# A change to a kernel

A Trainium2 kernel in Tile for eight cores. Each change is traced through the code before it is run; then its result is given, and at the end why.

## The inputs

From the reference program:

~~~python
kernel_name = 'mk_prb_d2_jaxref_r8_b97779'
~~~

The reference program's inputs, by name, type and shape, before any split over the cores:

~~~text
L0_attn_x: bfloat16 [2, 1024, 256]
L0_attn_Wq: bfloat16 [256, 256]
L0_attn_Wk: bfloat16 [256, 256]
L0_attn_Wv: bfloat16 [256, 256]
L0_attn_Wp: bfloat16 [256, 256]
L0_attn_bp: bfloat16 [256]
L0_ffn_W_fc: bfloat16 [1024, 256]
L0_ffn_W_proj: bfloat16 [256, 1024]
L1_attn_wq_a: bfloat16 [192, 256]
L1_attn_q_a_ln_w: bfloat16 [192]
L1_attn_wq_b: bfloat16 [3072, 192]
L1_attn_wkv_a: bfloat16 [128, 256]
L1_attn_kv_a_ln_w: bfloat16 [64]
L1_attn_wkv_b: bfloat16 [4096, 64]
L1_attn_wo: bfloat16 [256, 2048]
L1_ffn_w1: bfloat16 [704, 256]
L1_ffn_w2: bfloat16 [704, 256]
L1_ffn_w3: bfloat16 [256, 704]
~~~

## The kernel

This version passes the check below. Parts that the changes do not touch are left out, as marked.

~~~python
import numpy as np
import ml_dtypes
import concourse.bass as bass
from concourse import mybir, masks
CORES = ("core_a", "core_b", "hbm")
G = [list(range(8))]
L0_SHIFT = 50.0
L1_SHIFT = 0.0
# ... lines 9 to 15 stand in the diff
        "L0_attn_x": (None, CORES, None),
        "L0_attn_Wp": (None, None),
        "L0_ffn_W_fc": (CORES, None),
        "L0_ffn_W_proj": (None, CORES),
        "L1_attn_wq_a": (CORES, None),
        "L1_attn_wkv_a": (CORES, None),
        "L1_attn_wq_b": (CORES, None),
        "L1_attn_wkv_b": (CORES, None),
# ... lines 24 to 28 left out
def rope_tables():
    inv = 1.0 / 10000.0 ** (np.arange(0, 64, 2, dtype=np.float32) / 64)
    f = np.arange(1024, dtype=np.float32)[:, None] * inv[None, :]
    emb = np.concatenate([f, f], axis=-1)
    return np.cos(emb), np.sin(emb)
def core_table():
    cos, sin = rope_tables()
    tab = np.zeros((8, 128, 658), np.float32)
    ji = np.arange(128)
    for r in range(8):
        pos = 128 * (ji // 16) + 16 * r + ji % 16
        tab[r, :, 0:128] = np.tile(cos[pos].T, (2, 1))
        tab[r, :, 128:256] = np.tile(sin[pos].T, (2, 1))
        tab[r, :, 256:320] = cos[pos]
        s = sin[pos].copy()
        s[:, :32] *= -1.0
        tab[r, :, 320:384] = s
        key = np.arange(128)
# ... lines 47 to 53 stand in the diff
    m = np.zeros((64, 128), np.float32)
    for d in range(32):
        m[2 * d, d] = 1.0
        m[2 * d + 1, 32 + d] = 1.0
        m[2 * d + 1, 64 + d] = -1.0
        m[2 * d, 96 + d] = 1.0
    return m.astype(ml_dtypes.bfloat16)
def kernel(tc, ins, outs):
    nc = tc.nc
    dt = mybir.dt.bfloat16
    f32 = mybir.dt.float32
    A = mybir.ActivationFunctionType
    ALU = mybir.AluOpType
    AX = mybir.AxisListType
    out = outs[0]
    V, S, P, T = nc.vector, nc.scalar, nc.gpsimd, nc.tensor
    tab_d = nc.inline_tensor(core_table(), name="core_tab")
# ... lines 71 to 77 stand in the diff
            tc.psum_pool(name="psG", bufs=2) as psG, tc.manual_schedule():
        made = {}
        def tile(shape, name, dtype=dt):
            if name not in made:
                made[name] = sb.tile(shape, dtype, name=name)
            return made[name]
        def gps(shape, dtype=f32):
            return psG.tile(shape, dtype, name="g")
        def bcast(dst, src, pattern, kind="repeat", **kw):
            with tc.collective(replica_groups=G, shared_outs=[dst], sems=1) as cc:
                inc = cc.remote_dma_broadcast_einops(dst, src, remote_sem=cc.sems[0], **{kind: pattern}, **kw)
                cc.wait_inc(cc.sems[0], inc, acquire=[dst])
        def load(eng, shape, name, src):
            t = tile(shape, name)
            eng.dma_start(out=t[:], in_=src)
# ... lines 93 to 98 left out
        ident = load(S, [128, 128], "ident", tab_d[0, :, 530:658])
# ... lines 100 to 113 left out
        tri = load(nc.sync, [128, 128], "tri", tab_d[0, :, 402:530])
# ... lines 115 to 122 left out
        tab = load(nc.sync, [128, 402], "tab", tab_d[bass.ds(pid, 1), :, 0:402].rearrange("o p f -> (o p) f"))
        negh = tile([128, 4], "negh", f32)
        P.memset(negh[:], -0.5)
# ... lines 126 to 129 left out
        heat_ps = psA.tile([128, 512], f32, name="acc")
        quiet = []
        def heat(n, spare=None):
            for _ in range(0 if quiet else n):
                T.matmul(heat_ps[:] if spare is None else spare[:, 0], hot[:, 0:128], hot[:], start=True, stop=True)
        heat(5)
        shift0 = tile([128, 1], "shift0", f32)
        V.memset(shift0[:], -L0_SHIFT)
        sh1 = tile([128, 1], "sh1", f32)
        V.memset(sh1[:], -L1_SHIFT)
        warm = tile([128, 1], "warm", f32)
        S.activation(warm[:], shift0[:], A.Exp)
# ... lines 142 to 145 left out
        def rsqrt(out_, in_):
            P.tensor_tensor(out_, in_, negh[0:in_.shape[0], 0:in_.shape[1]], ALU.pow)
        def ln_stats(x, nm):
            st = tile([128, 2, 6], nm + "st", f32)
            mv = tile([128, 2, 2], nm + "mv", f32)
            rs = tile([128, 2], nm + "rs", f32)
            for b in range(2):
                V.bn_stats(st[:, b], x[:, b])
            for b in range(2):
                V.bn_aggr(mv[:, b], st[:, b])
            V.tensor_scalar(rs[:], mv[:, :, 1], 1e-5, None, ALU.add)
            rsqrt(rs[:], rs[:])
            return mv, rs
        def ln_apply(x, y, mv, rs):
            for b in range(2):
                V.tensor_scalar(y[:, b], x[:, b], mv[:, b, 0:1], rs[:, b:b + 1], ALU.subtract, ALU.mult)
        def layernorm(x, y, nm):
            ln_apply(x, y, *ln_stats(x, nm))
        def transpose2(y, yT):
            ps = gps([128, 2, 256], dt)
            for kc in range(2):
                for b in range(2):
                    T.transpose(ps[:, kc, 128 * b:128 * b + 128], y[:, b, 128 * kc:128 * kc + 128], ident[:])
            V.tensor_copy(yT[:], ps[:])
        xm = tile([128, 2, 256], "xm")
        bcast(xm[:].rearrange("p b e -> p (b e)"), x_own[:].rearrange("p b e -> p (b e)"), "R (S i) f -> S (R i) f", "rearrange")
# ... lines 172 to 189 left out
        def ternary(w, n, q, nm):
# ... lines 191 to 197 left out
            V.tensor_reduce(sc[:], wv, axis=AX.X, op=ALU.add, apply_absolute_value=True)
            V.tensor_scalar(scb[:], sc[:], 1.0 / 64, None, ALU.mult)
            V.tensor_scalar(scb[:], scb[:], 1e-8, None, ALU.max)
            V.tensor_scalar(th[:, 0], scb[:], 0.5, None, ALU.mult)
            V.tensor_scalar(th[:, 1], scb[:], -0.5, None, ALU.mult)
            yield
            V.tensor_tensor(gv[:, 0], wv, th[:, 0].unsqueeze(2).to_broadcast(b3), ALU.is_gt)
            V.tensor_tensor(gv[:, 1], wv, th[:, 1].unsqueeze(2).to_broadcast(b3), ALU.is_lt)
            yield
            V.tensor_tensor(gv[:, 2], gv[:, 0], gv[:, 1], ALU.subtract)
            V.tensor_tensor(q.rearrange("p (n k) -> p n k", k=64), gv[:, 2], scb[:].unsqueeze(2).to_broadcast(b3), ALU.mult)
            yield
        def transposed(dst, blocks, eng):
            ps = gps([128, 2, 256], dt)
            for kc in range(2):
                for o in range(2):
                    T.transpose(ps[:, kc, 128 * o:128 * o + 128], blocks(kc, o), ident[:])
            if eng is S:
                S.activation(dst, ps[:], A.Copy)
            else:
                V.tensor_copy(dst, ps[:])
        xT0 = tile([128, 2, 256], "xT0")
        transposed(xT0[:], lambda kc, o: x_own[:, o, 128 * kc:128 * kc + 128], V)
        mv0, rs0 = ln_stats(x_own, "ln0")
        heat(1)
        wT = tile([128, 2, 3, 256], "wT")
        def weightT(i):
            transposed(wT[:, :, i], lambda kc, o: wqkv[:, i, o, 128 * kc:128 * kc + 128], S)
# ... lines 226 to 232 stand in the diff
            V.tensor_scalar(tmp, sums, SUM_LO, None, ALU.is_ge)
            V.scalar_tensor_tensor(tmp, sums, SUM_HI, tmp, ALU.is_le, ALU.mult, accum_out=okc[:, col:col + 1])
        weightT(0)
        weightT(1)
        pkq = psS.tile([128, 2, 512], f32, name="S")
        pcs = psS.tile([128, 2, 512], f32, name="S")
        cs = tile([128, 3, 256], "cs")
        for kc in range(2):
            T.matmul(pcs[:, 0], ones[:], wT[:, kc, 0:2], start=(kc == 0), stop=(kc == 1))
        S.activation(cs[:, 0:2], pcs[:, 0].rearrange("p (k o) -> p k o", k=2), A.Copy)
# ... lines 243 to 246 left out
        for _ in ternary(wfc[:], 4, wfq[:], "tf"):
            pass
        tern = ternary(wpj[:].rearrange("p c e -> p (c e)"), 4, wpq[:], "tp")
        nmr = tile([128, 2], "nmr", f32)
        V.scalar_tensor_tensor(nmr[:], mv0[:, :, 0], -1.0, rs0[:], ALU.mult, ALU.mult)
# ... lines 252 to 257 left out
        def centred(dst, src, b, i):
            V.scalar_tensor_tensor(dst, j16(src), rs0[:, b:b + 1], j16(tb[:, b, i]), ALU.mult, ALU.add)
        for b in range(2):
            V.tensor_scalar(tb[:, b, 0:2], cs[:, 0:2], nmr[:, b:b + 1], None, ALU.mult)
            centred(kf[:, b], pkq[:, b, 0:256], b, 0)
            S.activation(ktk[:, b, :, 0:16], kf[:, b], A.Copy)
            P.tensor_tensor(ktk[:, b, :, 16:32], kf[:, b], ktk[:, b, :, 0:16], ALU.subtract)
            centred(qtk[:, b, :, 0:16], pkq[:, b, 256:512], b, 1)
            S.activation(qtk[:, b, :, 16:32], qtk[:, b, :, 0:16], A.Copy)
        pv = psG.tile([128, 2, 256], f32, name="g")
        pcv = psS.tile([128, 2, 512], f32, name="S")
        for kc in range(2):
            T.matmul(pcv[:, 0, 0:256], ones[:], wT[:, kc, 2], start=(kc == 0), stop=(kc == 1))
        S.activation(cs[:, 2], pcv[:, 0, 0:256], A.Copy)
# ... lines 272 to 277 left out
        def heads(src, dst, eng):
            ps = psS.tile([128, 16, 64], dt, name="S")
            for b in range(2):
                for j in range(16):
                    for hh in range(2):
                        h = 2 * b + hh
                        T.transpose(ps[32 * h:32 * h + 32, j], src[64 * hh:64 * hh + 64, b, j, :],
                                    ident[64 * hh:64 * hh + 64, 64 * hh:64 * hh + 64])
            dv = dst[:].rearrange("p (t j) -> p j t", j=16)
            S.activation(dv[:, 0:8], ps[:, 0:8], A.Copy)
            V.tensor_copy(dv[:, 8:16], ps[:, 8:16])
        qwf = tile([96, 2], "qwf", f32)
        P.tensor_copy(qwf[:], qw[:])
        def prep_out():
            transposed(woT[:], lambda hd, oc: wo[:, oc, 128 * hd:128 * hd + 128], S)
            ps = gps([128, 2, 40], dt)
            for k in range(2):
                T.transpose(ps[:, k], wqkva[:, 128 * k:128 * k + 128], ident[0:40, 0:40])
            S.activation(packB[:], ps[:].rearrange("p k m -> p (k m)"), A.Copy)
        def prep_q(ck):
            ps = gps([96, 384])
            for hd in range(2):
                T.matmul(ps[:, 64 - 64 * hd:128 - 64 * hd], wqbn[:, hd, 96 * ck:96 * ck + 96], wkvb[:, hd, 0, :], start=True, stop=True)
            for hd in range(2):
                T.matmul(ps[:, 128:384].rearrange("p (k h c) -> p k h c", k=2, h=2)[:, :, hd, :],
                         wqbp[:, hd, 96 * ck:96 * ck + 96], perm[:].rearrange("p (k c) -> p k c", k=2), start=True, stop=True)
            S.activation(packD[0:96, 256 + 384 * ck:256 + 384 * ck + 384], ps[:], A.Copy, scale=qwf[:, ck:ck + 1])
        next(tern)
        heads(qtk, QT, S)
        heads(ktk, KT, V)
        for b in range(2):
            V.tensor_scalar(tb[:, b, 2], cs[:, 2], nmr[:, b:b + 1], None, ALU.mult)
# ... lines 310 to 312 left out
        for _ in tern:
            pass
        for ck in range(2):
            prep_q(ck)
        ps = gps([128, 256])
        for hd in range(2):
            T.matmul(ps[64 * hd:64 * hd + 64, :], wkvb[:, hd, 1, :], woT[:, hd, :], start=True, stop=True)
        S.activation(packD[:, 0:256], ps[:], A.Copy)
        for half in range(2):
            ps = gps([128, 4, 128], dt)
            for k in range(4):
                T.transpose(ps[:, k], VT[:, 512 * half + 128 * k:512 * half + 128 * k + 128], ident[:])
            V.tensor_copy(Vt[:, 4 * half:4 * half + 4].rearrange("p k h d -> p k (h d)"), ps[:])
        ps = gps([128, 4, 128], dt)
        for k in range(2):
            T.transpose(ps[:, k], wfq[:, 128 * k:128 * k + 128], ident[:])
            T.transpose(ps[:, 2 + k], wpq[:, 128 * k:128 * k + 128], ident[:])
        S.activation(packA[:], ps[:].rearrange("p a b -> p (a b)"), A.Copy)
        gather = tc.collective(replica_groups=G, shared_outs=[allB[:], allA[:], allD[:], gall[:]], sems=4)
        cc = gather.__enter__()
        def share(k, dst, src):
            inc = cc.remote_dma_broadcast_einops(dst, src, remote_sem=cc.sems[k], repeat="R p f -> S p R f")
# ... lines 335 to 347 left out
        def bg_gsum():
            V.memset(gsum[:], 0.0)
            V.memset(ones32[:], 1.0)
            V.tensor_reduce(gsum[0:88, 0:2], w12[:], axis=AX.X, op=ALU.add, apply_absolute_value=True)
            V.tensor_reduce(gsum[0:32, 2:3], w3[:], axis=AX.X, op=ALU.add, apply_absolute_value=True)
# ... lines 353 to 363 left out
        def bg_gs1():
            V.tensor_reduce(gs1[:], gall[:].rearrange("p r k -> p k r"), axis=AX.X, op=ALU.add)
        def bg_gth():
            ps = gps([128, 4])
            T.matmul(ps[:], ones32[:], gs1[:], start=True, stop=True)
            V.tensor_scalar(gth[:, 0], ps[:, 0:3], 1.0 / (704 * 256), 1e-8, ALU.mult, ALU.add)
            V.tensor_scalar(gth[:, 1], gth[:, 0], -0.5, None, ALU.mult)
            V.tensor_scalar(gth[:, 0], gth[:, 0], 0.5, None, ALU.mult)
        def bg_w12():
            for i in range(2):
                V.tensor_scalar(w12g[:, i], w12[:, i], gth[0:88, 1, i:i + 1], None, ALU.is_lt)
                V.scalar_tensor_tensor(w12q[:, i], w12[:, i], gth[0:88, 0, i:i + 1], w12g[:, i], ALU.is_gt, ALU.subtract)
        def bg_w3():
            V.tensor_scalar(w3g[:], w3[:], gth[0:32, 1, 2:3], 0.5, ALU.is_lt, ALU.mult)
            V.tensor_scalar(w3q[:], w3[:], gth[0:32, 0, 2:3], 0.5, ALU.is_gt, ALU.mult)
            V.tensor_tensor(w3q[:], w3q[:], w3g[:], ALU.subtract)
        def bg_packW():
            ps = gps([128, 352], dt)
            for i in range(2):
                for kc in range(2):
                    T.transpose(ps[:, 176 * i + 88 * kc:176 * i + 88 * kc + 88], w12q[:, i, 128 * kc:128 * kc + 128], ident[0:88, 0:88])
            V.tensor_copy(packW[:].rearrange("p k m -> p (k m)"), ps[:])
        def bg_packC():
            ps = gps([128, 192], dt)
            for k in range(6):
                n = 128 if k < 5 else 64
                T.transpose(ps[0:n, 32 * k:32 * k + 32], w3q[:, 128 * k:128 * k + n], ident[0:32, 0:32])
            V.tensor_copy(packC[:, 0:160], ps[:, 0:160])
            V.tensor_copy(packC[0:64, 160:192], ps[0:64, 160:192])
        def bg_shareC():
            with tc.collective(replica_groups=G, shared_outs=[allC1[:], allC2[:]], sems=1) as cc:
                inc = 0
                for k in range(4):
                    inc += cc.remote_dma_broadcast_einops(allC1[:, k], packW[:, k], remote_sem=cc.sems[0], repeat="R p f -> S p R f")
                inc += cc.remote_dma_broadcast_einops(allC2[:].rearrange("p r k m -> p r (k m)"), packC[:], remote_sem=cc.sems[0], repeat="R p f -> S p R f")
                cc.wait_inc(cc.sems[0], inc, acquire=[allC1[:], allC2[:]])
        def bg_hid(r2):
            ps = gps([128, 2, 256])
            for u in range(2):
                r = 2 * r2 + u
                for kc in range(2):
                    T.matmul(ps[:, u], allA[:, r, 128 * kc:128 * kc + 128], xnmT[:, kc, :], start=(kc == 0), stop=(kc == 1))
            sl = slice(2 * r2, 2 * r2 + 2)
            hr = wk.tile([128, 2, 256], dt, name="hr")
            V.tensor_scalar(hr[:], ps[:], 0.0, None, ALU.max)
            V.tensor_tensor(h2[:, sl], hr[:], hr[:], ALU.mult)
        def bg_gram():
            ps = gps([128, 2, 128])
# ... lines 412 to 416 left out
            for b in range(2):
                V.scalar_tensor_tensor(gj[:], ps[:, b], 1.0 / 1024, ident[:], ALU.mult, ALU.mult, accum_out=fr[:, b:b + 1])
            V.tensor_scalar(fr[:], fr[:], F32_EPS, None, ALU.add)
            rsqrt(fr[:], fr[:])
        def bg_proj(b):
            if b == 0:
                hold["proj"] = gps([128, 2, 256])
            ps = hold["proj"]
            for r in range(8):
                T.matmul(ps[:, b], h2[:, r, 128 * b:128 * b + 128], allA[:, r, 256:512], start=(r == 0), stop=(r == 7))
        xb = tile([128, 2, 256], "xb", f32)
        def bg_bias():
            P.tensor_tensor(xb[:], xm[:], bp[:].unsqueeze(1).to_broadcast([128, 2, 256]), ALU.add)
        def bg_x1():
            for b in range(2):
                V.scalar_tensor_tensor(x1b[:, b], hold["proj"][:, b], fr[:, b:b + 1], xb[:, b], ALU.mult, ALU.add)
# ... lines 433 to 439 stand in the diff
        accs = {}
        ptiles = {}
        def scores0(s):
            c, kb = steps[s]
            o = max(0, 128 * kb - 512 * c)
            n = 512 - o
            p = pt.tile([128, 4, 512], dt, name="p")
            ptiles[s] = p
            for hp in range(2):
                st = psS.tile([128, 2, 512], f32, name="S")
                for u in range(2):
                    h = 2 * hp + u
# ... lines 452 to 458 stand in the diff
            c, kb = steps[s]
            o = max(0, 128 * kb - 512 * c)
            n = 512 - o
            if kb == 0:
                accs[c] = psA.tile([128, 512], f32, name="acc")
            acc = accs[c]
            p = ptiles.pop(s)
            for h in range(4):
# ... lines 467 to 474 stand in the diff
                values0(s - 1)
            for f in side.get(s, ()):
# ... lines 477 to 500 stand in the diff
            return ps
        def exact0():
            nc.sync.dma_start(out=tile([128, 2, 512], "iota", f32)[:].rearrange("p u k -> p (u k)"), in_=iota_d[:].partition_broadcast(128))
            rows = load_f32(row_d)
            xo = tile([128, 4, 32], "xo")
            xr = tile([128, 1], "xr", f32)
            for qb in range(8):
                for h in range(4):
                    hs = slice(32 * h, 32 * h + 32)
                    ps = exact_rows(QT[hs, 128 * qb:128 * qb + 128], [KT[hs, 512 * u:512 * u + 512] for u in range(2)],
                                    rows[:, qb:qb + 1], 0.25, [Vt[:, j, h, :] for j in range(8)])
                    V.reciprocal(xr[:], ps[:, 16:17])
                    V.tensor_scalar(xo[:, h], ps[:], xr[:], None, ALU.mult)
                ps = gps([128, 128], dt)
                T.transpose(ps[:], xo[:].rearrange("p h d -> p (h d)"), ident[:])
                V.tensor_copy(ctxS[:, :, 16 * qb:16 * qb + 16], ps[:].rearrange("p (s i) -> p s i", i=16))
        def load_f32(src):
# ... lines 518 to 526 stand in the diff
            for k in range(8):
                T.transpose(ps[:, k].rearrange("p h d -> p (h d)"), ctxR[:, k], ident[:])
            sums0 = ps[:, :, :, 16]
            V.reciprocal(rc[:], sums0)
            for b in range(2):
                V.tensor_tensor(ctx[:, b], ps[:, :, 2 * b:2 * b + 2, 0:16],
                                rc[:, :, 2 * b:2 * b + 2].unsqueeze(3).to_broadcast([128, 8, 2, 16]), ALU.mult)
            if not exact:
                count_safe(0, sums0, tile([128, 8, 4], "oks", f32)[:])
            heat(3)
            ctxT = tile([128, 2, 2, 128], "ctxT")
            for b in range(2):
                ps = gps([128, 2, 128], dt)
                for kc in range(2):
                    T.transpose(ps[:, kc], ctx[:, b, 4 * kc:4 * kc + 4].rearrange("p r h d -> p (r h d)"), ident[:])
                (V.tensor_copy if b == 0 else S.copy)(ctxT[:, b], ps[:])
# ... lines 543 to 545 left out
            v1 = tile([128, 2], "v1", f32)
            rs1 = tile([128, 2], "rs1", f32)
            xcT = tile([128, 2, 256], "xcT")
            for b in range(2):
                ps = gps([128, 256])
                for kc in range(2):
                    T.matmul(ps[:], ctxT[:, b, kc], wpT[:, kc, :], start=(kc == 0), stop=(kc == 1))
                V.tensor_tensor(x1[:, b], ps[:], x1b[:, b], ALU.add)
                V.bn_stats(st1[:, b], x1[:, b])
                V.bn_aggr(mv1[:, b], st1[:, b])
                V.tensor_scalar(xc[:, b], x1[:, b], mv1[:, b, 0:1], None, ALU.subtract)
            heat(7)
            V.tensor_scalar(v1[:], mv1[:, :, 1], 1e-5, None, ALU.add)
            rsqrt(rs1[:], v1[:])
            ps = gps([128, 2, 256], dt)
            for b in range(2):
                for kc in range(2):
                    T.transpose(ps[:, kc, 128 * b:128 * b + 128], xc[:, b, 128 * kc:128 * kc + 128], ident[:])
            heat(2)
            V.tensor_copy(xcT[:], ps[:])
            lat = psS.tile([128, 2, 512], f32, name="S")
            for lo, hi, o0 in ((0, 16, 0), (16, 40, 128)):
                for b in range(2):
                    for kc in range(2):
                        T.matmul(lat[:, b, o0:o0 + 8 * (hi - lo)], xcT[:, kc, 128 * b:128 * b + 128], allB[:, :, kc, lo:hi],
                                 start=(kc == 0), stop=(kc == 1))
            heat(8)
            ktok = tile([128, 2, 128], "ktok")
            qn = tile([128, 2, 192], "qn")
            ss = tile([128, 4], "ss", f32)
            rr = tile([128, 4], "rr", f32)
            junk = tile([128, 192], "junk")
# ... lines 578 to 589 stand in the diff
            V.tensor_tensor(ka[:].rearrange("p b (t n) -> p b t n", t=2), kp, tr[:, :, 0:64].rearrange("p b (t n) -> p b t n", t=2), ALU.mult)
# ... lines 591 to 598 stand in the diff
            ps = gps([128, 2, 128], dt)
            for b in range(2):
                T.transpose(ps[:, b], ktok[:, b], ident[:])
            V.tensor_copy(kTl[:], ps[:])
            kvl = tile([128, 2, 64], "kvl")
            V.tensor_copy(kvl[:], ktok[:, :, 64:128])
            for b in range(2):
# ... lines 606 to 612 stand in the diff
                cc.wait_inc(cc.sems[0], inc, acquire=[kTg[:]])
                inc = cc.remote_dma_broadcast_einops(kvg[:].rearrange("p j b c -> p j (b c)"), kvl[:].rearrange("p b c -> p (b c)"),
                                                     remote_sem=cc.sems[1], repeat="R (j i) f -> S (R i) j f", sizes={"i": 16})
                cc.wait_inc(cc.sems[1], inc, acquire=[kvg[:]])
            qlT = tile([96, 2, 256], "qlT")
            ps = gps([96, 2, 256], dt)
# ... lines 619 to 657 stand in the diff
                ps = gps([128, 2, 256])
                for i in range(2):
                    for kc in range(2):
                        T.matmul(ps[0:n, i], allC1[:, 2 * i + kc].rearrange("p r m -> p (r m)")[:, 128 * k:128 * k + n], xlT[:, kc, :],
                                 start=(kc == 0), stop=(kc == 1))
                th = wk.tile([128, 256], f32, name="th")
                S.activation(th[0:n], ps[0:n, 0], A.Tanh, scale=0.5)
                V.scalar_tensor_tensor(hid[0:n, k], th[0:n], 1.0, ps[0:n, 1], ALU.add, ALU.mult)
            def ffn_out(b):
                ps = gps([128, 256])
                for k in range(6):
                    n = 128 if k < 5 else 64
# ... lines 670 to 677 stand in the diff
            anybad = tile([1, 1], "anybad", mybir.dt.int32)
            og = tile([128, 2, 8, 256], "og")
            of = out.rearrange("b (j p) e -> p j b e", p=128)
            def attn_out(b, q4):
                ps = gps([128, 256])
                for R in range(4 * q4, 4 * q4 + 4):
                    T.matmul(ps[:], xT[:, R, b, :], allD[:, R, 0:256], start=(R == 4 * q4), stop=(R == 4 * q4 + 3))
                if q4 == 0:
                    V.tensor_tensor(x1[:, b], ps[:], x1[:, b], ALU.add)
                else:
                    V.tensor_tensor(ob[:, b], ps[:], x1[:, b], ALU.add)
                    with tc.collective(replica_groups=G, shared_outs=[og[:, b], bads[:]], sems=2) as cc:
                        if b == 1 and not exact:
                            inc = cc.remote_dma_broadcast_einops(bads[:], bad[:], remote_sem=cc.sems[1], repeat="R p f -> S p R f")
                            cc.wait_inc(cc.sems[1], inc, acquire=[bads[:]])
                        inc = cc.remote_dma_broadcast_einops(og[:, b], ob[:, b], remote_sem=cc.sems[0], repeat="R (j i) f -> S (R i) j f", sizes={"i": 16})
# ... lines 694 to 764 stand in the diff
                b, q4, j = steps1[s]
# ... lines 766 to 802 stand in the diff
                        T.transpose(ps[:], xo[:].rearrange("p u c -> p (u c)"), ident[:])
                        V.tensor_copy(xT[:, R, b, :], ps[:])
# ... lines 805 to 818 stand in the diff
            V.tensor_reduce(anybad[:], bads[:].rearrange("p r k -> p (r k)"), axis=AX.X, op=ALU.max)
            return anybad
        flag = nc.values_load(after_attention(False)[0:1, 0:1], min_val=0, max_val=1)
        with tc.If(flag > 0):
            quiet.append(1)
            exact0()
            after_attention(True)
~~~

## The check

Each version is built for the chip and then run in the instruction-level simulator with its race detector on. The run must end, and the outputs must be finite and agree with the reference within bounds. A version can fail by a data race, a semaphore race, a deadlock, NaN or inf, wrong values, a read of memory that it has not written, or a refusal by the build. The simulator fills memory that was never written with NaN and refuses most reads of bytes that still belong to an earlier tile. Tile gives a tile its slot at its first write; tiles of one tag take their slots in the order in which the code first writes them, while other ready work may be reordered; a deadlock over slots is found when the kernel is built.

## Change 1, to the kernel above

~~~diff
--- before.py
+++ after.py
@@ -9,7 +9,6 @@
 SUM_LO, SUM_HI = 1e-31, 1e35
 MASKED = -3e38
 QK_SCALE = 192.0 ** -0.5
-BIG = 3e38
 F32_EPS = 1.1920929e-07
 def input_shard_spec():
     return {
@@ -47,7 +46,7 @@
         tab[r, :, 384:400] = ((16 * r + np.arange(16))[None, :] >= key[:, None])
         tab[r, :, 400] = 128 * (ji // 16) + 16 * r
         tab[r, :, 401] = ji % 16
-        tab[r, :, 402:530] = BIG * (key[None, :] >= key[:, None])
+        tab[r, :, 402:530] = (key[None, :] >= key[:, None])
         tab[r, :, 530:658] = np.eye(128)
     return tab.astype(ml_dtypes.bfloat16)
 def perm_table():
@@ -71,7 +70,6 @@
     perm_d = nc.inline_tensor(perm_table(), name="perm_tab")
     iota_d = nc.inline_tensor(np.arange(1024, dtype=np.float32), name="iota_tab")
     row_d = nc.inline_tensor((np.arange(128)[:, None] + 128 * np.arange(8)[None, :]).astype(np.float32), name="row_tab")
-    klo_d = nc.inline_tensor(-((np.arange(128) % 32) >= 16).astype(np.float32).reshape(128, 1), name="klo_tab")
     with tc.sbuf_pool(name="sb", bufs=1) as sb, tc.sbuf_pool(name="wk", bufs=2) as wk, \
             tc.sbuf_pool(name="pt", bufs=4) as pt, \
             tc.psum_pool(name="psS", bufs=2) as psS, tc.psum_pool(name="psA", bufs=2) as psA, \
@@ -226,7 +224,9 @@
         P.memset(vtk[:], 1.0)
         P.memset(packD[:, 256:1024], 0.0)
         P.memset(packC[:], 0.0)
-        okc = tile([128, 5], "okc", f32)
+        kvo = tile([128, 8, 2, 65], "kvo")
+        P.memset(kvo[:, :, :, 64:65], 1.0)
+        okc = tile([128, 2], "okc", f32)
         onecol = tile([128, 1], "onecol", f32)
         V.memset(onecol[:], 1.0)
         def count_safe(col, sums, tmp):
@@ -433,7 +433,7 @@
         side = {
             0: [bg_gsum, bg_ln_stats], 1: [bg_ln_apply], 2: [bg_gs1, bg_xnmT], 3: [bg_gth, bg_wpT],
             4: [lambda: bg_hid(0), bg_w12], 5: [lambda: bg_hid(1), bg_packW, bg_w3], 6: [lambda: bg_hid(2), bg_packC, bg_shareC],
-            7: [lambda: bg_hid(3)], 8: [bg_gram, bg_bias], 9: [lambda: bg_proj(0)], 10: [lambda: bg_proj(1), bg_x1],
+            7: [lambda: bg_hid(3)], 8: [bg_gram, bg_bias], 9: [lambda: bg_proj(0)], 10: [lambda: bg_proj(1)],
         }
         ctxS = tile([128, 8, 128], "ctxS")
         steps = [(c, kb) for c in range(2) for kb in range(4 * c + 4)]
@@ -452,7 +452,10 @@
                     T.matmul(st[:, u, 0:n], KT[32 * h:32 * h + 32, 128 * kb:128 * kb + 128],
                              QT[32 * h:32 * h + 32, 512 * c + o:512 * c + 512], start=True, stop=True)
                 S.activation(p[:, 2 * hp:2 * hp + 2, 0:n], st[:, :, 0:n], A.Exp, bias=shift0[:], scale=0.25)
-                if kb >= 4 * c:
+                if s == 11:
+                    V.tensor_tensor(p[:, 2 * hp:2 * hp + 2, 0:128], p[:, 2 * hp:2 * hp + 2, 0:128],
+                                    tri[:].unsqueeze(1).to_broadcast([128, 2, 128]), ALU.mult)
+                elif kb >= 4 * c:
                     P.affine_select(p[:, 2 * hp:2 * hp + 2, 0:128], p[:, 2 * hp:2 * hp + 2, 0:128], pattern=[[0, 2], [1, 128]],
                                     compare_op=ALU.is_ge, fill=0.0, base=0, channel_multiplier=-1)
         def values0(s):
@@ -467,8 +470,9 @@
                 T.matmul(acc[32 * h:32 * h + 32, o:512], Vt[:, kb, h, :], p[:, h, 0:n],
                          start=(kb == 0), stop=(kb == 4 * c + 3))
             if kb == 4 * c + 3:
-                V.tensor_copy(ctxS[:, :, 64 * c:64 * c + 64].rearrange("p s (j i) -> p j s i", i=16),
-                              acc[:].rearrange("p (j s i) -> p j s i", j=4, s=8))
+                for jj, copy in ((0, S.copy), (2, V.tensor_copy)):
+                    copy(ctxS[:, :, 64 * c + 16 * jj:64 * c + 16 * jj + 32].rearrange("p s (j i) -> p j s i", i=16),
+                         acc[:].rearrange("p (j s i) -> p j s i", j=4, s=8)[:, jj:jj + 2])
         for s in range(12):
             scores0(s)
             if s > 0:
@@ -477,24 +481,25 @@
                 f()
             heat((2, 1, 1, 0, 2, 2, 2, 2, 1, 0, 0, 0)[s])
         values0(11)
+        bg_x1()
         heat(6)
         def exact_rows(lhsT, rhs, pos, scale, values):
             st = psS.tile([128, 2, 512], f32, name="S")
             for u in range(2):
                 T.matmul(st[:, u], lhsT, rhs[u], start=True, stop=True)
             xs = pt.tile([128, 2, 512], f32, name="p")
-            xp = pt.tile([128, 8, 128], dt, name="p1")
-            xpT = pt.tile([128, 8, 128], dt, name="p1")
+            xpq = pt.tile([128, 2, 8, 128], dt, name="p")
+            xp, xpT = xpq[:, 0], xpq[:, 1]
             mx = tile([128, 1], "mx", f32)
             V.tensor_scalar(xs[:], tile([128, 2, 512], "iota", f32)[:], pos, MASKED, ALU.is_gt, ALU.mult)
             V.tensor_tensor(xs[:], st[:], xs[:], ALU.add)
             V.tensor_reduce(mx[:], xs[:].rearrange("p u k -> p (u k)"), axis=AX.X, op=ALU.max)
             V.tensor_scalar(mx[:], mx[:], -scale, None, ALU.mult)
-            S.activation(xp[:].rearrange("p j k -> p (j k)"), xs[:].rearrange("p u k -> p (u k)"), A.Exp, bias=mx[:], scale=scale)
+            S.activation(xp.rearrange("p j k -> p (j k)"), xs[:].rearrange("p u k -> p (u k)"), A.Exp, bias=mx[:], scale=scale)
             ps = gps([128, 8, 128], dt)
             for j in range(8):
                 T.transpose(ps[:, j], xp[:, j], ident[:])
-            V.tensor_copy(xpT[:], ps[:])
+            V.tensor_copy(xpT, ps[:])
             ps = gps([128, values[0].shape[-1]])
             for j in range(8):
                 T.matmul(ps[:], xpT[:, j], values[j], start=(j == 0), stop=(j == 7))
@@ -518,9 +523,18 @@
             t = tile([128, 8], "rows", f32)
             nc.sync.dma_start(out=t[:], in_=src[:, :])
             return t
+        p1 = []
         def after_attention(exact):
             ctxR = tile([128, 8, 128], "ctxR")
             bcast(ctxR[:], ctxS[:], "R p S f -> S p R f", "rearrange")
+            if not exact:
+                for k in range(4):
+                    pp = pt.tile([128, 2, 8, 128], dt, name="p")
+                    for u in range(2):
+                        j = 2 * k + u
+                        if j:
+                            P.memset(pp[:, u, :, 0:16 * j], 0.0)
+                        p1.append(pp[:, u])
             ctx = tile([128, 2, 8, 2, 16], "ctx")
             rc = tile([128, 8, 4], "rc", f32)
             ps = gps([128, 8, 4, 32], dt)
@@ -578,12 +592,20 @@
             tr = tile([128, 2, 128], "tr")
             for b in range(2):
                 V.tensor_scalar(tr[:, b], tab[:, 256:384], rs1[:, b:b + 1], None, ALU.mult)
-            for b in range(2):
-                S.activation(junk[:, 0:64], lat[:, b, 0:64], A.Square, scale=0.125, accum_out=ss[:, b:b + 1])
-            for b in range(2):
-                S.activation(junk[:], lat[:, b, 128:320], A.Square, scale=192.0 ** -0.5, accum_out=ss[:, 2 + b:3 + b])
-            V.scalar_tensor_tensor(rr[:, 0:2], v1[:], 1e-6, ss[:, 0:2], ALU.mult, ALU.add)
-            rsqrt(rr[:, 0:2], rr[:, 0:2])
+            S.activation(junk[:, 0:64], lat[:, 0, 0:64], A.Square, scale=0.125, accum_out=ss[:, 0:1])
+            S.activation(junk[:], lat[:, 0, 128:320], A.Square, scale=192.0 ** -0.5, accum_out=ss[:, 2:3])
+            qst = tile([128, 2, 6], "qst", f32)
+            qmv = tile([128, 2, 2], "qmv", f32)
+            V.bn_stats(qst[:, 0], lat[:, 1, 0:64])
+            V.bn_stats(qst[:, 1], lat[:, 1, 128:320])
+            V.bn_aggr(qmv[:, 0], qst[:, 0])
+            V.bn_aggr(qmv[:, 1], qst[:, 1])
+            ssv = ss[:].rearrange("p (k b) -> p k b", k=2)[:, :, 1]
+            V.tensor_tensor(ssv, qmv[:, :, 0], qmv[:, :, 0], ALU.mult)
+            V.tensor_tensor(ssv, ssv, qmv[:, :, 1], ALU.add)
+            V.scalar_tensor_tensor(rr[:].rearrange("p (k b) -> p k b", k=2), v1[:].unsqueeze(1).to_broadcast([128, 2, 2]), 1e-6,
+                                   ss[:].rearrange("p (k b) -> p k b", k=2), ALU.mult, ALU.add)
+            rsqrt(rr[:], rr[:])
             kp = lat[:, :, 64:128].rearrange("p b (n t) -> p b t n", t=2)
             ka = tile([128, 2, 64], "ka")
             kb_ = tile([128, 2, 64], "kb_")
@@ -591,8 +613,6 @@
             for t in range(2):
                 V.tensor_tensor(kb_[:, :, 32 * t:32 * t + 32], kp[:, :, 1 - t], tr[:, :, 64 + 32 * t:96 + 32 * t], ALU.mult)
             V.tensor_tensor(ktok[:, :, 0:64], ka[:], kb_[:], ALU.add)
-            V.scalar_tensor_tensor(rr[:, 2:4], v1[:], 1e-6, ss[:, 2:4], ALU.mult, ALU.add)
-            rsqrt(rr[:, 2:4], rr[:, 2:4])
             for b in range(2):
                 V.scalar_tensor_tensor(ktok[:, b, 64:128], lat[:, b, 0:64], rr[:, b:b + 1], kvw[:], ALU.mult, ALU.mult)
             kTl = tile([128, 2, 128], "kTl")
@@ -606,7 +626,6 @@
                 S.activation(qn[:, b], lat[:, b, 128:320], A.Copy, scale=rr[:, 2 + b:3 + b])
             kTg = tile([128, 8, 2, 128], "kTg")
             kvg = tile([128, 8, 2, 64], "kvg")
-            kvo = tile([128, 8, 2, 192], "kvo")
             with tc.collective(replica_groups=G, shared_outs=[kTg[:], kvg[:]], sems=2) as cc:
                 inc = cc.remote_dma_broadcast_einops(kTg[:].rearrange("p r b t -> p r (b t)"), kTl[:].rearrange("p b t -> p (b t)"),
                                                      remote_sem=cc.sems[0], repeat="R p f -> S p R f")
@@ -619,39 +638,37 @@
             for b in range(2):
                 for ck in range(2):
                     T.transpose(ps[:, ck, 128 * b:128 * b + 128], qn[:, b, 96 * ck:96 * ck + 96], ident[:])
-            S.activation(qlT[:], ps[:], A.Copy)
+            V.tensor_copy(qlT[:, 0], ps[:, 0])
+            S.activation(qlT[:, 1], ps[:, 1], A.Copy)
             heat(2)
-            kTA = tile([128, 2, 8, 128], "kTA")
-            kTB = tile([128, 2, 8, 128], "kTB")
+            kTB = tile([128, 8, 2, 128], "kTB")
             def key_blocks(b):
-                src = kTg[:, :, b, :].rearrange("p r (j i) -> p j r i", i=16)
-                V.tensor_copy(kTA[:, b].rearrange("p j (r i) -> p j r i", i=16), src)
-                V.tensor_copy(kTB[64:128, b], kTA[0:64, b])
-                V.tensor_copy(kTB[0:64, b], kTA[64:128, b])
-                P.tensor_copy(kvo[:, :, b, 64:128], kvg[:, :, b, :])
+                V.tensor_copy(kTB[64:128, :, b, :], kTg[0:64, :, b, :])
+                S.copy(kTB[0:64, :, b, :], kTg[64:128, :, b, :])
+                P.tensor_copy(kvo[:, :, b, 0:64], kvg[:, :, b, :])
             qT = tile([128, 2, 2, 8, 128], "qT")
             cossin = tab[:, 0:256].rearrange("p (k t) -> p k t", k=2).unsqueeze(2).to_broadcast([128, 2, 2, 128])
             wqv = allD[0:96, :, 256:1024].rearrange("p r (k m) -> p r k m", k=2)
-            def queries(R, early=False):
+            def queries(b, c, early=False):
                 if early:
                     st = psS.tile([128, 2, 512], f32, name="S")
-                    psp = st[:, 0].rearrange("p (k t) -> p k t", k=2)
-                    psa = st[:, 1, 0:256]
+                    psp = st[:, 0].rearrange("p (k u t) -> p k u t", k=2, u=2)
+                    psa = st[:, 1, 0:256].rearrange("p (u t) -> p u t", u=2)
                 else:
-                    psp = gps([128, 2, 256])
-                    psa = gps([128, 256])
-                for k in range(2):
-                    for ck in range(2):
-                        T.matmul(psp[:, k], wqv[:, R, ck, 128 + 128 * k:256 + 128 * k], qlT[:, ck, :], start=(ck == 0), stop=(ck == 1))
-                for ck in range(2):
-                    T.matmul(psa[:, :], wqv[:, R, ck, 0:128], qlT[:, ck, :], start=(ck == 0), stop=(ck == 1))
+                    psp = gps([128, 2, 2, 128])[:]
+                    psa = gps([128, 2, 128])[:]
+                Rs = slice(2 * c, 2 * c + 2)
+                for k in range(3):
+                    for u in range(2):
+                        for ck in range(2):
+                            T.matmul(psp[:, k, u] if k < 2 else psa[:, u], wqv[:, 2 * c + u, ck, (128 + 128 * k) % 384:(128 + 128 * k) % 384 + 128],
+                                     qlT[:, ck, 128 * b:128 * b + 128], start=(ck == 0), stop=(ck == 1))
                 c12 = wk.tile([128, 2, 2, 128], dt, name="c12")
-                V.tensor_tensor(c12[:], psp[:, :, :].rearrange("p k (b t) -> p k b t", b=2), cossin, ALU.mult)
-                pa = psa[:, :].rearrange("p (b t) -> p b t", b=2)
-                S.activation(qT[0:64, 1, :, R, :], pa[0:64], A.Copy)
-                S.activation(qT[64:128, 0, :, R, :], pa[64:128], A.Copy)
-                V.tensor_tensor(qT[0:64, 0, :, R, :], c12[0:64, 0], c12[0:64, 1], ALU.add)
-                (P if early else V).tensor_tensor(qT[64:128, 1, :, R, :], c12[64:128, 0], c12[64:128, 1], ALU.add)
+                V.tensor_tensor(c12[:], psp, cossin, ALU.mult)
+                S.activation(qT[0:64, 1, b, Rs, :], psa[0:64], A.Copy)
+                S.activation(qT[64:128, 0, b, Rs, :], psa[64:128], A.Copy)
+                V.tensor_tensor(qT[0:64, 0, b, Rs, :], c12[0:64, 0], c12[0:64, 1], ALU.add)
+                V.tensor_tensor(qT[64:128, 1, b, Rs, :], c12[64:128, 0], c12[64:128, 1], ALU.add)
             hid = tile([128, 6, 256], "hid")
             def ffn_chunk(k):
                 n = 128 if k < 5 else 64
@@ -670,8 +687,7 @@
                     T.matmul(ps[:], hid[0:n, k, 128 * b:128 * b + 128], allC2[0:n, :, k, :], start=(k == 0), stop=(k == 5))
                 V.tensor_tensor(x1[:, b], ps[:], x1[:, b], ALU.add)
             xT = tile([128, 8, 2, 128], "xT")
-            P.memset(kvo[:, :, :, 0:64], 1.0)
-            P.memset(kvo[:, :, :, 128:192], 1.0)
+            sums1 = tile([128, 4, 2, 4], "sums1", f32)
             ob = tile([128, 2, 256], "ob")
             bad = tile([1, 1], "bad", f32)
             bads = tile([1, 8, 1], "bads", f32)
@@ -694,71 +710,50 @@
                         cc.wait_inc(cc.sems[0], inc, acquire=[og[:, b]])
                     for k in range(2):
                         nc.sync.dma_start(out=of[:, 4 * k:4 * k + 4, b, :], in_=og[:, b, 4 * k:4 * k + 4])
-            queries(0, True)
-            queries(1, True)
+            queries(0, 0, True)
+            queries(0, 1, True)
             key_blocks(0)
-            queries(2, True)
-            queries(3, True)
             xl = tile([128, 2, 256], "xl")
             xlT = tile([128, 2, 256], "xlT")
-            def background1():
+            def bg_xl():
                 for b in range(2):
                     V.tensor_scalar(xl[:, b], xc[:, b], rs1[:, b:b + 1], None, ALU.mult)
-                transpose2(xl, xlT)
-                yield
-                for R in range(4, 8):
-                    queries(R)
-                    yield
-                    if R == 7:
-                        key_blocks(1)
-                for k in range(6):
-                    ffn_chunk(k)
-                    yield
-                ffn_out(0)
-                yield
-                ffn_out(1)
-                yield
-            bg = background1()
+            work = {
+                2: [lambda: queries(0, 2), bg_xl], 4: [lambda: queries(0, 3)], 5: [lambda: transpose2(xl, xlT)], 6: [lambda: ffn_chunk(0)],
+                10: [lambda: queries(1, 0)], 12: [lambda: queries(1, 1)], 13: [lambda: key_blocks(1)], 14: [lambda: ffn_chunk(1)],
+                15: [lambda: ffn_chunk(2)], 18: [lambda: queries(1, 2)], 20: [lambda: queries(1, 3)], 21: [lambda: ffn_chunk(3)],
+                22: [lambda: ffn_chunk(4)], 23: [lambda: ffn_chunk(5)], 27: [lambda: ffn_out(0)], 28: [lambda: ffn_out(1)],
+            }
             m16 = tab[:, 384:400].unsqueeze(1).to_broadcast([128, 8, 16])
-            def normalise(b, q4, a1, a2):
-                sa = wk.tile([128, 4, 128], dt, name="sa")
-                V.tensor_copy(sa[:], a1[:])
-                sb_ = wk.tile([128, 4, 128], dt, name="sb_")
-                S.activation(sb_[:], a2[:], A.Copy)
+            def normalise(b, q4, aa):
                 last = b == 1 and q4 == 1
+                rc1 = wk.tile([128, 2, 4], f32, name="rc1")
+                xn = wk.tile([128, 4, 2, 64], dt, name="xn")
+                for u in range(2):
+                    V.reciprocal(rc1[:, u], aa[u][:, :, 64])
+                    V.tensor_tensor(xn[:, :, u, :], aa[u][:, :, 0:64], rc1[:, u].unsqueeze(2).to_broadcast([128, 4, 64]), ALU.mult)
+                for u in range(2):
+                    V.tensor_copy(sums1[:, 2 * b + q4, u], aa[u][:, :, 64])
                 if last:
                     heat(4, psS.tile([128, 2, 512], f32, name="S"))
                 yield
-                ps = gps([128, 4, 2])
+                ps = gps([128, 4, 128], dt)
                 for k in range(4):
-                    T.matmul(ps[:, k, 0:1], sa[:, k], ident[:, 64:65], start=True, stop=True)
-                    T.matmul(ps[:, k, 1:2], sb_[:, k], ident[:, 0:1], start=True, stop=True)
-                rc1 = wk.tile([128, 4, 2], f32, name="rc1")
-                V.reciprocal(rc1[:], ps[:])
-                rb = wk.tile([128, 4, 2, 64], dt, name="rb")
-                V.tensor_copy(rb[:], rc1[:].unsqueeze(3).to_broadcast([128, 4, 2, 64]))
-                count_safe(1 + 2 * b + q4, ps[:], wk.tile([128, 4, 2], f32, name="okt")[:])
+                    T.transpose(ps[:, k], xn[:, k].rearrange("p u c -> p (u c)"), ident[:])
                 if last:
+                    heat(2, psS.tile([128, 2, 512], f32, name="S"))
+                V.tensor_copy(xT[:, 4 * q4:4 * q4 + 4, b, :], ps[:])
+                if last:
+                    count_safe(1, sums1[:], tile([128, 4, 2, 4], "okt", f32)[:])
                     okn = tile([128, 1], "okn", f32)
-                    V.tensor_reduce(okn[:], okc[:], axis=AX.X, op=ALU.add)
-                    pn = psA.tile([128, 4, 128], f32, name="acc")
+                    V.tensor_tensor(okn[:], okc[:, 0:1], okc[:, 1:2], ALU.add)
+                    pn = psA.tile([128, 4, 65], f32, name="acc")
                     T.matmul(pn[0:1, 0, 0:1], okn[:], onecol[:], start=True, stop=True)
                     V.tensor_scalar(bad[:], pn[0:1, 0, 0:1], 128.0 * 64 - 0.5, None, ALU.is_lt)
-                if last:
-                    heat(4, psS.tile([128, 2, 512], f32, name="S"))
-                yield
-                ps = gps([128, 4, 128])
-                for k in range(4):
-                    T.matmul(ps[:, k], rb[:, k].rearrange("p h c -> p (h c)"), ident[:], start=True, stop=True)
-                for lo, src in ((0, sa), (64, sb_)):
-                    V.tensor_tensor(xT[lo:lo + 64, 4 * q4:4 * q4 + 4, b, :], ps[lo:lo + 64], src[lo:lo + 64], ALU.mult)
-                if last:
-                    heat(5, psS.tile([128, 2, 512], f32, name="S"))
                 yield
                 attn_out(b, q4)
                 yield
             steps1 = [(b, q4, j) for b in range(2) for q4 in range(2) for j in range(8)]
-            pts1 = {}
             acc1 = {}
             pend = []
             def scores1(s):
@@ -766,37 +761,37 @@
                 n = 128 - 16 * j
                 st = psS.tile([128, 2, 512], f32, name="S")
                 sv = st[:, :, 0:4 * n].rearrange("p u (h q) -> p u h q", q=n)
-                for u, kk in enumerate((kTA, kTB)):
-                    T.matmul(sv[:, u], kk[:, b, j, :], qT[:, u, b, 4 * q4:4 * q4 + 4, 16 * j:128], start=True, stop=True)
-                p = pt.tile([128, 8, 128], dt, name="p1")
-                pts1[s] = p
-                S.activation(p[:, :, 0:n].rearrange("p (u h) q -> p u h q", u=2), sv, A.Exp, bias=sh1[:], scale=QK_SCALE)
-                V.tensor_tensor(p[:, :, 0:16], p[:, :, 0:16], m16, ALU.mult)
+                for u, kk in enumerate((kTg, kTB)):
+                    T.matmul(sv[:, u], kk[:, :, b, 16 * j:16 * j + 16], qT[:, u, b, 4 * q4:4 * q4 + 4, 16 * j:128], start=True, stop=True)
+                p = p1[j]
+                S.activation(p[:, :, 16 * j:128].rearrange("p (u h) q -> p u h q", u=2), sv, A.Exp, bias=sh1[:], scale=QK_SCALE)
+                V.tensor_tensor(p[:, :, 16 * j:16 * j + 16], p[:, :, 16 * j:16 * j + 16], m16, ALU.mult)
             def values1(s):
                 b, q4, j = steps1[s]
-                n = 128 - 16 * j
                 if j == 0:
-                    acc1[b, q4] = (psA.tile([128, 4, 128], f32, name="acc"), psA.tile([128, 4, 128], f32, name="acc"))
-                a1, a2 = acc1[b, q4]
-                p = pts1.pop(s)
-                T.matmul(a1[:, :, 16 * j:128], kvo[:, j, b, 64:192], p[:, 0:4, 0:n], start=(j == 0), stop=(j == 7))
-                T.matmul(a2[:, :, 16 * j:128], kvo[:, j, b, 0:128], p[:, 4:8, 0:n], start=(j == 0), stop=(j == 7))
+                    acc1[b, q4] = (psA.tile([128, 4, 65], f32, name="acc"), psA.tile([128, 4, 65], f32, name="acc"))
+                aa = acc1[b, q4]
+                p = p1[j]
+                for h in range(8):
+                    T.matmul(aa[h // 4][:, h % 4], p[:, h], kvo[:, j, b, :], start=(j == 0), stop=(j == 7))
                 if j == 7:
-                    g = normalise(b, q4, a1, a2)
+                    g = normalise(b, q4, aa)
                     next(g)
                     pend.append(g)
             if exact:
-                for _ in bg:
-                    pass
+                for s in sorted(work):
+                    for f in work[s]:
+                        f()
                 own = tile([128, 1], "own", f32)
                 V.tensor_tensor(own[:], tab[:, 400:401], tab[:, 401:402], ALU.add)
                 xo = tile([128, 2, 64], "xo1")
                 xr = tile([128, 1], "xr", f32)
                 for b in range(2):
                     for R in range(8):
-                        for u, kk in enumerate((kTA, kTB)):
-                            ps = exact_rows(qT[:, u, b, R, :], [kk[:, b, 4 * v:4 * v + 4, :] for v in range(2)], own[:], QK_SCALE,
-                                            [kvo[:, j, b, 64:192] for j in range(8)])
+                        for u, kk in enumerate((kTg, kTB)):
+                            kj = kk[:, :, b, :].rearrange("p r (j i) -> p j r i", i=16)
+                            ps = exact_rows(qT[:, u, b, R, :], [kj[:, 4 * v:4 * v + 4] for v in range(2)], own[:], QK_SCALE,
+                                            [kvo[:, j, b, :] for j in range(8)])
                             V.reciprocal(xr[:], ps[:, 64:65])
                             V.tensor_scalar(xo[:, u], ps[:, 0:64], xr[:], None, ALU.mult)
                         ps = gps([128, 128], dt)
@@ -805,14 +800,15 @@
                     attn_out(b, 0)
                     attn_out(b, 1)
                 return
-            for s in range(34):
+            for s in range(35):
+                if s >= 3:
+                    values1(s - 3)
                 if s < 32:
                     scores1(s)
-                if s >= 2:
-                    values1(s - 2)
-                if pend and next(pend[0], 1):
+                if pend and s % 8 != 2 and next(pend[0], 1):
                     pend.pop(0)
-                next(bg, None)
+                for f in work.get(s, ()):
+                    f()
             for g in pend:
                 for _ in g:
                     pass
~~~

### Trace

1. Hunks in order, no judgement.
 - `BIG` removed; table columns 402:530 become 0/1; `klo_d` removed.
 - `kvo` becomes `[128, 8, 2, 65]`, with column 64 memset early; `okc` shrinks to 2 columns.
 - `bg_x1` moves to after `values0(11)`.
 - Step 11's mask moves to VectorE with `tri`; the `acc` to `ctxS` copy is split between ScalarE and VectorE.
 - `exact_rows` packs `xp` and `xpT` into one tile of tag `p`; tag `p1` disappears.
 - `after_attention` takes four `p` tiles as eight persistent probability buffers `p1[j]`, with leading zeros.
 - The statistics of `lat[:, 1]` move to VectorE; one `rsqrt` covers all four columns of `rr`.
 - `kTA` goes; `kTB` is re-laid out; `queries` takes `(b, c)`.
 - `normalise` and `values1` are turned round: probabilities stationary, `kvo` moving, output `[128, 4, 65]` in tag `acc`.
 - The background generator becomes the `work` table; the loop has 35 trips with lag 3.

2. Mask at step 11. `steps[11]` is c=1, kb=7, so o=384 and n=128. `key[None,:] >= key[:,None]` is one where query column >= key row, the same condition as the `affine_select` with `channel_multiplier=-1`. The multiply has two SBUF inputs, both from partition 0. The `jj` copies cover j = 0..1 and 2..3, columns 64c to 64c+63. Both read one bank, and Tile serialises two engines on a bank. Closed. Whether a left-out line uses `BIG` or `klo_d` cannot be seen.

3. `bg_x1` moved. `hold["proj"]` is a `g` tile taken at s=9. `bg_proj(1)` runs at s=10, step 11 has no side work, and `bg_x1()` comes before the next `gps`. The slot is released in time.

4. Slots of tag `p`. Each tile is 4 KiB: 4*512*2, 2*512*4 and 2*8*128*2 bytes agree. The four layer 0 tiles of s=8..11 are last read by `values0(11)`, before `pp` is first written, so four slots serve four `pp` tiles. Is any byte of `p1[j]` read unwritten? For j=0, `scores1` writes 0:128; for j=3 the memset writes 0:48 and `scores1` writes 48:128; for j=7 they write 0:112 and 112:128. All 128 columns are covered, and the zeros survive reuse since each round rewrites only from 16j. On the exact path `p1` is no longer read. Closed.

5. Statistics. `ss` is ordered (k b). ScalarE fills columns 0 and 2 from `lat[:, 0]`; `ssv` fills columns 1 and 3 with mean² + variance, which is the mean square. The two engines read different banks of `lat`. `v1` broadcast over k matches (k b), and `negh` has four columns. Closed.

6. Keys and queries. `kTg[:, :, b, 16j:16j+16]` runs (r, i), giving 128 key columns in the partition order of `kvg`, `(R i)`. `kTB` swaps the halves 0:64 and 64:128, matching `qT[:, 1]`. The weight offsets `(128 + 128k) % 384` are 128, 256, 0: the two rope parts, then `psa`. Each (k, u) group finishes both `ck` before the next starts, so a later start disturbs only finished sums. `key_blocks(1)` at s=13 precedes `scores1(16)`. Closed.

7. `acc` slots. `values1(7)` runs at s=10, and `normalise` reads both tiles fully before its first yield. `values1(8)` at s=11 then takes both slots. `pn` comes after the last pair has been read. No cycle. `[128, 4, 65]` fp32 is 1040 bytes, so four heads share one bank.

8. Accumulation in that shared bank. The lines are `for h in range(8):` and `T.matmul(aa[h // 4][:, h % 4], p[:, h], kvo[:, j, b, :], start=(j == 0), stop=(j == 7))`. The groups are per h, but the loop over j is outside, so four groups are open at once in one bank on all four quadrants. Does a start at h=1 harm h=0? The Trainium skill (PSUM) states that a first matmul clears the written bits of the whole 2 KiB bank on the quadrants it writes, and that two open groups there cannot both use it.
 - j=0, h=0: clears the bank, writes columns 0:65 and sets their bits.
 - j=0, h=1: clears all again, then sets 65:130. The bits of 0:65 are now clear.
 - j=0, h=2 and h=3: the same; afterwards only 195:260 have bits set.
 - j=1, h=0: start is false and the bits are clear, so it overwrites. The j=0 partial sum is lost. The same happens to h=1 and h=2; h=3 adds.
 - j=2..7: all bits are set, and all add.
 - h=4..7 repeat this in the second tile.
 So heads 0, 1, 2 and 4, 5, 6 lose key block 0. The replaced `values1` had one group per `acc` tile, so it did not meet this.

9. What the loss leaves. Queries 0:16 have only key block 0: `p1[1]` through `p1[7]` hold zeros in columns 0:16. For these rows j=1 overwrites with 0 and the rest add 0, so `aa[u][:, k, 64]` is exactly 0 for k = 0, 1, 2. `V.reciprocal(rc1[:, u], aa[u][:, :, 64])` gives inf. The following multiply forms 0 * inf = NaN in `xn`. The transposes carry it to `xT`, and `attn_out` spreads it to `ob`. This depends on no schedule.

10. Does the fallback rescue it? `sums1` holds zeros below `SUM_LO`, so in partitions 0:16 the two `count_safe` counts add up to fewer than 64 and `bad` becomes 1. The `tc.If(flag > 0)` branch would then recompute with `exact_rows`, whose groups are not interleaved, and could rewrite `out`. But the inf and NaN have by then been produced on the first path, at (b=0, q4=0), long before the flag is read. Were they not noticed, the final output could still be right.

11. Remaining places. The count bound 128*64 matches 32 sums from layer 0 plus 32 from `sums1`. In `exact_rows`, the rearranged `kj` has three free dimensions with 512 elements, equal to `st[:, u]`. `kvo` column 64 is written at the start and never overwritten, since `key_blocks` writes 0:64. SBUF shrinks: `p1`, `kTA` and the wide `kvo` are gone.

12. Weighing. The one certain fault is in `values1`: four interleaved groups per bank, each with its own start. By the skill's page it leads to inf from the reciprocal of zero sums, then to NaN in the attention output. Wrong finite values in later queries come with it but rank behind. The forecast is a failure by NaN or inf, with a small remainder for the fallback hiding it or for an objection to the overlapping groups.

Verdict before the run: it produces NaN or inf (chance of passing: 5 in 100).

### Result

The version was refused by the build.

~~~text
AssertionError: matmul: the stationary operand (lhsT) lowers to [[2048, 128], [256, 8], [1, 16]], which must be a [K, M] pattern with exactly one free dimension (got 3 dims including the partition dim); slice or rearrange lhsT so its free dims merge (the compiler back end: "RHS AP can only have one free dimension")
~~~

## Trying a fix

The pattern [[2048, 128], [256, 8], [1, 16]] is `kk[:, :, b, 16 * j:16 * j + 16]` of `kTg` or `kTB` in `scores1`: a row of 8*2*128 elements, r stepping 256, i stepping 1. A stationary operand allows one free dimension. Dropping `kTA` and re-laying `kTB` caused this; step 6 checked only the order. The keys need contiguous blocks per j, which one local copy supplies; `exact_rows` then reads contiguous blocks too. Two hidden faults are mended as well. Step 8 holds: each bank needs one start, at h % 4 == 0, the other heads overwriting cleared bits. Also, `values1(15)` runs at s=18 and `attn_out(0, 1)` at s=20, reading `x1[:, 0]`, while `work` adds `ffn_out(0)` at 27, so batch 0 loses it. It must run by 19.

~~~diff
--- before.py
+++ after.py
@@ -642,8 +642,11 @@
             S.activation(qlT[:, 1], ps[:, 1], A.Copy)
             heat(2)
-            kTB = tile([128, 8, 2, 128], "kTB")
+            kTA = tile([128, 2, 8, 128], "kTA")
+            kTB = tile([128, 2, 8, 128], "kTB")
             def key_blocks(b):
-                V.tensor_copy(kTB[64:128, :, b, :], kTg[0:64, :, b, :])
-                S.copy(kTB[0:64, :, b, :], kTg[64:128, :, b, :])
+                src = kTg[:, :, b, :].rearrange("p r (j i) -> p j r i", i=16)
+                V.tensor_copy(kTA[:, b].rearrange("p j (r i) -> p j r i", i=16), src)
+                V.tensor_copy(kTB[64:128, b], kTA[0:64, b])
+                S.copy(kTB[0:64, b], kTA[64:128, b])
                 P.tensor_copy(kvo[:, :, b, 0:64], kvg[:, :, b, :])
             qT = tile([128, 2, 2, 8, 128], "qT")
@@ -722,6 +725,7 @@
                 2: [lambda: queries(0, 2), bg_xl], 4: [lambda: queries(0, 3)], 5: [lambda: transpose2(xl, xlT)], 6: [lambda: ffn_chunk(0)],
                 10: [lambda: queries(1, 0)], 12: [lambda: queries(1, 1)], 13: [lambda: key_blocks(1)], 14: [lambda: ffn_chunk(1)],
-                15: [lambda: ffn_chunk(2)], 18: [lambda: queries(1, 2)], 20: [lambda: queries(1, 3)], 21: [lambda: ffn_chunk(3)],
-                22: [lambda: ffn_chunk(4)], 23: [lambda: ffn_chunk(5)], 27: [lambda: ffn_out(0)], 28: [lambda: ffn_out(1)],
+                15: [lambda: ffn_chunk(2)], 16: [lambda: ffn_chunk(3)], 17: [lambda: ffn_chunk(4)],
+                18: [lambda: queries(1, 2), lambda: ffn_chunk(5)], 19: [lambda: ffn_out(0)], 20: [lambda: queries(1, 3)],
+                28: [lambda: ffn_out(1)],
             }
             m16 = tab[:, 384:400].unsqueeze(1).to_broadcast([128, 8, 16])
@@ -762,6 +766,6 @@
                 st = psS.tile([128, 2, 512], f32, name="S")
                 sv = st[:, :, 0:4 * n].rearrange("p u (h q) -> p u h q", q=n)
-                for u, kk in enumerate((kTg, kTB)):
-                    T.matmul(sv[:, u], kk[:, :, b, 16 * j:16 * j + 16], qT[:, u, b, 4 * q4:4 * q4 + 4, 16 * j:128], start=True, stop=True)
+                for u, kk in enumerate((kTA, kTB)):
+                    T.matmul(sv[:, u], kk[:, b, j, :], qT[:, u, b, 4 * q4:4 * q4 + 4, 16 * j:128], start=True, stop=True)
                 p = p1[j]
                 S.activation(p[:, :, 16 * j:128].rearrange("p (u h) q -> p u h q", u=2), sv, A.Exp, bias=sh1[:], scale=QK_SCALE)
@@ -774,5 +778,6 @@
                 p = p1[j]
                 for h in range(8):
-                    T.matmul(aa[h // 4][:, h % 4], p[:, h], kvo[:, j, b, :], start=(j == 0), stop=(j == 7))
+                    T.matmul(aa[h // 4][:, h % 4], p[:, h], kvo[:, j, b, :],
+                             start=(j == 0 and h % 4 == 0), stop=(j == 7 and h % 4 == 3))
                 if j == 7:
                     g = normalise(b, q4, aa)
@@ -789,7 +794,6 @@
                 for b in range(2):
                     for R in range(8):
-                        for u, kk in enumerate((kTg, kTB)):
-                            kj = kk[:, :, b, :].rearrange("p r (j i) -> p j r i", i=16)
-                            ps = exact_rows(qT[:, u, b, R, :], [kj[:, 4 * v:4 * v + 4] for v in range(2)], own[:], QK_SCALE,
+                        for u, kk in enumerate((kTA, kTB)):
+                            ps = exact_rows(qT[:, u, b, R, :], [kk[:, b, 4 * v:4 * v + 4, :] for v in range(2)], own[:], QK_SCALE,
                                             [kvo[:, j, b, :] for j in range(8)])
                             V.reciprocal(xr[:], ps[:, 64:65])
~~~

Each key operand becomes 128 contiguous columns, so the refusal goes. One start per `acc` bank keeps key block 0 for all heads and nonzero sums for the first queries. `ffn_out(0)` at 19 precedes the read at 20. `kTA` costs 4 KiB per partition, less than the 8 KiB freed by tag `p1`. Risks are an objection to the shared group, a left-out use of a removed name, or another fault the refusal hid. Chance of passing: 77 in 100.

The patched version passed the check.

The run confirms that the patched version passes the check; it was not run on a chip. The patch cures the refused operand. No run tested the start/stop hunk or the moved `ffn_chunk` and `ffn_out(0)` calls alone, so those two rest on reading. Given up are the direct use of `kTg` as key operand, the new layout of `kTB`, the start and stop for each head in `values1` and the later placement of `ffn_chunk(3)` to `ffn_chunk(5)` and `ffn_out(0)`; the rest of the change stays.

## Why change 1 failed

The deciding rule comes from the build's message: a matmul's stationary operand must have exactly one free dimension after adjacent dimensions are merged. Before the change, `kTA` and `kTB` held each key block as 128 adjacent elements, and `kk[:, b, j, :]` met the rule in `scores1`. The same 128 keys in the right order are not enough.

On a chip. The build refuses this version, so no program exists and nothing reaches a chip.

The trace in hindsight. Step 6 closed the keys on the order and count of the elements. Whether a stationary operand may have two free dimensions was never asked. The steps were computable from `kTg = tile([128, 8, 2, 128], "kTg")`, and the removed `kTA` copy, which made r and i adjacent, showed that the layout mattered.

Step 8's fault, four open groups in one bank with a start each, follows from the skill's PSUM page and the code, but no run showed it: the refusal came first. The patched version follows that page's idiom of one first matmul per bank, with later groups overwriting.

Step 12 called that fault the one certain fault and ranked it first. It was not the only one: the operand is refused at build, before any value exists, and by the code `ffn_out(0)` ran too late.

The trace checked the `work` table for `key_blocks(1)` before `scores1(16)`, but not for `ffn_out(0)` against `attn_out(0, 1)`, which reads `x1[:, 0]` for the output. This, too, was found by reading and isolated by no run.

To carry over. When a change alters the buffer, layout or slice behind a matmul's stationary operand, as when it drops a rearranging copy, write out the operand's [step, count] pairs and check that the free dimensions merge into one, not only that the element order is right.
